# A change to a kernel

A Trainium2 kernel in raw Bass. Each change is traced through the code before it is run; then its result is given, and at the end why.

## The inputs

From the reference program:

~~~python
kernel_name = 'mk_seq_postln_d2_jaxref_r8_070d94'
~~~

The reference program's inputs, by name, type and shape:

~~~text
L0_attn_x: float32 [1, 2048, 128]
L0_attn_Wq: float32 [128, 1024]
L0_attn_Wk: float32 [128, 1024]
L0_attn_Wv: float32 [128, 1024]
L0_attn_Wo: float32 [1024, 128]
L0_attn_bo: float32 [128]
L0_ffn_W1: float32 [512, 128]
L0_ffn_b1: float32 [512]
L0_ffn_W2: float32 [128, 512]
L0_ffn_b2: float32 [128]
L1_attn_qkv_w: float32 [192, 128]
L1_attn_qkv_alpha: float32 [192, 1]
L1_attn_bias_q: float32 [1, 16, 1, 1]
L1_attn_bias_k: float32 [1, 16, 1, 1]
L1_attn_q_alpha: float32 [1, 16, 1, 1]
L1_attn_q_zp: float32 [1, 16, 1, 1]
L1_attn_k_alpha: float32 [1, 16, 1, 1]
L1_attn_k_zp: float32 [1, 16, 1, 1]
L1_attn_v_alpha: float32 [1, 16, 1, 1]
L1_attn_v_zp: float32 [1, 16, 1, 1]
L1_attn_attn_alpha: float32 [1, 16, 1, 1]
L1_attn_attn_zp: float32 [1, 16, 1, 1]
L1_attn_proj_w: float32 [128, 64]
L1_attn_proj_b: float32 [128]
L1_attn_proj_alpha: float32 [128, 1]
L1_ffn_Wg: float32 [128, 16]
L1_ffn_bg: float32 [16]
L1_ffn_W1: float32 [16, 128, 512]
L1_ffn_b1: float32 [16, 512]
L1_ffn_W2: float32 [16, 512, 128]
L1_ffn_b2: float32 [16, 128]
~~~

## The kernel

This version passes the check below. Parts that the changes do not touch are left out, as marked.

~~~python
from contextlib import ExitStack
import numpy as np
import concourse.bass as bass
from concourse import mybir
F32 = mybir.dt.float32
F16 = mybir.dt.float16
BF16 = mybir.dt.bfloat16
I32 = mybir.dt.int32
U32 = mybir.dt.uint32
ALU = mybir.AluOpType
ACT = mybir.ActivationFunctionType
AX = mybir.AxisListType.X
P = 128
S = 2048
D = 128
TILES = S // P
HEADS = 16
HD = 64
PAIRS = HEADS // 2
GROUPS = TILES // 4
RAW_MASK = -8e9
EXP_SCALE = 1.0 / 8.0
VW = 2 * HD + 1
VSTRIDE = VW + 1
ACC = 256
# ... lines 26 to 32 left out
        self.last = pair == 2 * group + 1
# ... lines 34 to 38 left out
NU = len(UNITS)
BODY = 2 * NU
# ... lines 41 to 75 left out
JOBS_PER_TRIP = 2 * sum(len(p) for p in PLAN)
# ... lines 77 to 80 left out
        self.before = index // 2 + (0 if trip is None else trip * (JOBS_PER_TRIP // 2))
        self.head = head
        self.side = head % 2
        self.kind = what[0]
# ... lines 85 to 101 left out
        steps, head, back = range(NU, BODY), 2, JOBS_PER_TRIP // 2
    else:
        steps, back = range(BODY), 0
# ... lines 105 to 110 left out
        def keep(name, shape, dt=F32):
            return kept.enter_context(nc.sbuf_tensor(name, shape, dt))
        def sb(name, shape, dt=F32):
            return ctx.enter_context(nc.sbuf_tensor(name, shape, dt))
        self.psum = kept.enter_context(nc.psum_tensor("psum", [P, 8, 512], F32))
        self.x = keep("x", [P, TILES, D])
        self.heads_out = keep("heads_out", [P, TILES, HEADS * HD])
        self.ident = keep("ident", [P, P])
# ... lines 119 to 150 left out
def setup(nc, m, ins, early, sem):
    wraw = [m.heads_out[:, t, :] for t in range(3)]
    loaded, consts, turned, ready = sem("loaded"), sem("consts"), sem("turned"), sem("ready")
    x_loaded = sem("x_loaded")
    cast, moved = sem("cast"), sem("moved")
    with nc.Block() as block:
# ... lines 157 to 167 left out
        def _(pool):
# ... lines 169 to 172 left out
            pool.affine_select(out=m.ident[:], in_=m.ident[:], compare_op=ALU.not_equal, fill=1.0,
                               base=0, pattern=[[-1, P]], channel_multiplier=1).then_inc(consts, 1)
            pool.affine_select(out=m.mask_ik[:], in_=m.mask_ik[:], compare_op=ALU.is_ge, fill=RAW_MASK,
                               base=0, pattern=[[-1, P]], channel_multiplier=1).then_inc(consts, 1)
            pool.affine_select(out=m.mask_ki[:], in_=m.mask_ki[:], compare_op=ALU.is_ge, fill=RAW_MASK,
                               base=0, pattern=[[1, P]], channel_multiplier=-1).then_inc(consts, 1)
# ... lines 179 to 221 left out
def attention(nc, m, sem):
# ... lines 223 to 229 left out
    exp_done = sem("exp_done")
# ... lines 231 to 241 left out
    with nc.Block() as block:
        @block.tensor
        def _(pe):
            def run(job):
                full, free = bank_full[job.bank], bank_free[job.bank]
# ... lines 247 to 288 left out
            def scores(trip, s):
# ... lines 290 to 294 left out
                if u.first:
                    job, back = shift_job(trip, head, u.group)
# ... lines 297 to 339 left out
        def _(act):
            def run(job):
                full, free = bank_full[job.bank], bank_free[job.bank]
                src = m.bank[job.bank]
# ... lines 344 to 369 left out
            def copy_acc(trip, s):
# ... lines 371 to 374 left out
                for b in range(2):
                    src = m.acc[b].rearrange("p (t n) -> p t n", n=ACC)[:, :, 0:VW]
# ... lines 377 to 393 left out
        def _(dve):
            def run(job):
                full, free = bank_full[job.bank], bank_free[job.bank]
                src = m.bank[job.bank]
# ... lines 398 to 472 left out
        def _(sp):
            def spread(heads, side):
                hi, lo = m.kq_hi, m.kq_lo
                for dst, src in ((m.k_hh[side][0:HD, :], hi[0:HD, :]), (m.q_hl[side][0:HD, :], hi[HD:P, :]),
                                 (m.k_hh[side][HD:P, :], hi[0:HD, :]), (m.q_hl[side][HD:P, :], lo[HD:P, :]),
                                 (m.k_l1[side][0:HD, :], lo[0:HD, :]), (m.q_hm[side][0:HD, :], hi[HD:P, :])):
                    sp.dma_start(dst, src).then_inc(kq_spread, 16)
            last = [j for j in jobs_of(None, None) if j.kind == "kq"][-2:]
            for j in last:
                sp.wait_ge(bank_free[j.bank], j.before + 1)
            spread(0, 0)
            with sp.Fori(0, PAIRS) as trip:
                for head in range(2):
                    for j in [j for j in jobs_of(trip, head * NU + LAST_KQ) if j.kind == "kq"]:
                        sp.wait_ge(bank_free[j.bank], j.before + 1)
                    spread(None, (head + 1) % 2)
ROUND = 12582912.0
EPS = 1e-5
FF = 512
FT = FF // P
Q1 = 64
H1 = 4
# ... lines 495 to 500 stand in the diff
          "L1_attn_q_zp", "L1_attn_k_zp", "L1_attn_v_zp", "L1_attn_attn_alpha", "L1_attn_attn_zp"]
BQ, BK, QA, KA, VA, QZ, KZ, VZ, AA, AZ = range(10)
class Chain:
    def __init__(self, engine, sem, base=0):
        self.engine, self.sem, self.base, self.count = engine, sem, base, 0
    def mark(self, instruction):
        instruction.then_inc(self.sem, 1)
        self.count += 1
    def wait(self):
        self.engine.wait_ge(self.sem, self.base + self.count)
    def step(self, instruction):
        self.mark(instruction)
        self.wait()
def moments(dve, c, stats, mv):
    c.mark(dve.tensor_tensor(mv[:, :, 0:2], stats[:, :, 1:3], stats[:, :, 4:6], ALU.add))
    c.step(dve.tensor_tensor(mv[:, :, 2:3], stats[:, :, 1:2], stats[:, :, 4:5], ALU.subtract))
    c.step(dve.scalar_tensor_tensor(mv[:, :, 3:4], mv[:, :, 2:3], 0.25, mv[:, :, 2:3], ALU.mult, ALU.mult))
    c.mark(dve.tensor_scalar(mv[:, :, 0:1], mv[:, :, 0:1], 0.5, None, ALU.mult))
    c.step(dve.scalar_tensor_tensor(mv[:, :, 1:2], mv[:, :, 1:2], 1.0 / D, mv[:, :, 3:4], ALU.mult, ALU.add))
class Tail:
    def __init__(self, nc, m, ctx):
        def sb(name, shape, dt=F32):
            return ctx.enter_context(nc.sbuf_tensor(name, shape, dt))
        self.nc = nc
        self.ew1 = sb("ew1", [P, SLOTS, FF])
        self.ew2 = sb("ew2", [P, SLOTS, FT, D])
        self.eb2 = sb("eb2", [P, EXPERTS, D])
        self.x2 = sb("x2", [P, TILES, D])
# ... lines 529 to 535 left out
        self.y1 = m.x
        self.free = m.heads_out[:].rearrange("p t n -> p (t n)")
# ... lines 538 to 540 left out
        self.pb_b = sb("pb_b", [P, D])
        self.bg_b = sb("bg_b", [P, EXPERTS])
# ... lines 543 to 545 left out
        self.sb = lambda name, shape, dt=F32: ctx.enter_context(self.nc.sbuf_tensor(name, shape, dt))
def load_expert(queue, t, ins, e):
    s = e % SLOTS
    queue.dma_start(t.ew1[:, s, :], ins["L1_ffn_W1"][e, :, :]).then_inc(t.w_loaded[s], 16)
    queue.dma_start(t.ew2[:, s, :, :], ins["L1_ffn_W2"][e, :, :].rearrange("(f p) n -> p f n", p=P))\
        .then_inc(t.w_loaded[s], 16)
def layer0_rest(nc, m, t, ins, early, sem):
    sb = t.sb
# ... lines 554 to 559 left out
    qkv = sb("qkv", [Q1, 3, D])
    qkv_a = sb("qkv_a", [Q1, 3, 1])
    qkv_ia = sb("qkv_ia", [Q1, 3, 1])
    qkv_q = sb("qkv_q", [Q1, 3, D], F16)
# ... lines 564 to 566 left out
    rounded = sb("rounded", [P, FF])
# ... lines 568 to 571 left out
    stats = sb("stats", [P, 4, 6])
    mv = sb("mv", [P, 4, 4])
    rstd = sb("rstd", [P, 4])
    dev = sb("dev", [P, 4])
# ... lines 576 to 589 left out
    loaded = sem("r_loaded")
    bo_loaded, b2_loaded, qkv_loaded = sem("bo_loaded"), sem("b2_loaded"), sem("qkv_loaded")
    xb_done = sem("xb_done")
    wo_hi_done, wo_lo_done = sem("wo_hi_done"), sem("wo_lo_done")
    sums_made, sums_added = sem("sums_made"), sem("sums_added")
# ... lines 595 to 601 stand in the diff
    ot_lo_first, ot_lo_done = sem("ot_lo_first"), sem("ot_lo_done")
    y_done, y_read = sem("y_done"), sem("y_read")
    def pair(name):
        return [sem(f"{name}0"), sem(f"{name}1")]
    dev_asked, dev_done = pair("dev_asked"), pair("dev_done")
# ... lines 607 to 611 left out
    up_lo_done, down_done = sem("up_lo_done"), sem("down_done")
    chain = sem("r_chain")
# ... lines 614 to 619 left out
    with nc.Block() as block:
        @block.sync
        def _(sp):
            with nc.allow_non_contiguous_dma("small parameters, once"):
                sp.dma_start(t.bo_b[:], ins["L0_attn_bo"].partition_broadcast(P)).then_inc(bo_loaded, 16)
                sp.dma_start(qkv[:], ins["L1_attn_qkv_w"].rearrange("(a p) n -> p a n", p=Q1)).then_inc(qkv_loaded, 16)
# ... lines 626 to 641 left out
        def _(pe):
# ... lines 643 to 687 left out
            def up_product(g, f):
                if f == 0:
                    pe.wait_ge(xt_done[0], g + 1)
                if f >= 2:
                    pe.wait_ge(up_done, g * FT + f - 1)
# ... lines 693 to 695 left out
            def down_product(g):
                pe.wait_ge(up_lo_done, (g + 1) * FT)
# ... lines 698 to 702 left out
                last.then_inc(down_done, 1)
# ... lines 704 to 712 left out
            pe.wait_ge(quantised, 1)
            for f in range(FT):
                pe.transpose(halves(up_bank[0])[:, f * P:(f + 1) * P], w1q[:, f * P:(f + 1) * P], m.ident16[:])
                last = pe.transpose(halves(up_bank[1])[:, f * P:(f + 1) * P], w2q[:, f * P:(f + 1) * P], m.ident16[:])
# ... lines 717 to 723 stand in the diff
            def step(g):
                ffn, norm, projection = g >= 0, g + 1 < GROUPS, g + 2 < GROUPS
                def half(j):
                    if projection:
                        if j < 8:
                            turn_o(g + 2, j)
                        if j > 1:
                            project(g + 2, j - 2)
                if ffn:
                    up_product(g, 0)
                    up_product(g, 1)
                half(0)
                if ffn:
                    up_product(g, 2)
                half(1)
                if ffn:
                    up_product(g, 3)
                half(2)
                half(3)
                if norm:
                    turn_x(g + 1, 0)
                half(4)
                if g > 0:
                    range_product(g - 1)
                if ffn:
                    if g == 0:
                        pe.wait_ge(w_placed, 2)
                    down_product(g)
                half(5)
                half(6)
                half(7)
                half(8)
                half(9)
                if ffn:
                    turn_x(g, 1)
                else:
                    turn_qkv()
# ... lines 761 to 764 left out
        def _(act):
# ... lines 766 to 779 left out
            def place_x(g, n):
                dst = x1t[g % 2][:] if n == 0 else t.x2t[:, :, g * G:(g + 1) * G]
# ... lines 782 to 793 left out
            def step(g):
                ffn, norm, projection = g >= 0, g + 1 < GROUPS, g + 2 < GROUPS
                def half(j):
                    if projection:
                        high_o(g + 2, j)
                if ffn:
                    relu(g, 0)
                    relu(g, 1)
                half(0)
                if norm:
                    deviation(g + 1, 0)
                if ffn:
                    relu(g, 2)
                half(1)
                if ffn:
                    relu(g, 3)
                if norm:
                    high_x(g + 1, 0)
                half(2)
                half(3)
                if norm:
                    place_x(g + 1, 0)
                half(4)
                half(5)
                if ffn:
                    deviation(g, 1)
                half(6)
                half(7)
                if ffn:
                    high_x(g, 1)
                    place_x(g, 1)
                else:
                    act.wait_ge(w_turned, 2)
                    act.activation(t.wkq1[:], halves(down_bank)[:, 0:3 * Q1], ACT.Copy).then_inc(w_placed, 1)
# ... lines 828 to 830 left out
        def _(dve):
# ... lines 832 to 836 left out
            dve.tensor_reduce(part[:, 1:2], m.ffn_w2[:], AX, ALU.add, apply_absolute_value=True).then_inc(sums_made, 1)
            dve.wait_ge(wo_hi_done, 1)
            dve.tensor_tensor(wo_lo[:], m.wo[:], wo_hi[:], ALU.subtract).then_inc(wo_lo_done, 1)
# ... lines 840 to 842 left out
            dve.reciprocal(inv_gamma[:], gamma[:])
            dve.reciprocal(qkv_ia[:], qkv_a[:]).then_inc(scale_made, 1)
            dve.wait_ge(bo_loaded, 16)
            for j in range(8):
                low_o(dve, 0, j).then_inc(ot_lo_first, 1)
                if j % 2:
# ... lines 849 to 854 stand in the diff
                c.wait()
                moments(dve, c, stats, mv)
                dve.tensor_scalar(rstd[:], mv[:, :, 1], EPS, None, ALU.add).then_inc(dev_asked[n], 1)
                dve.wait_ge(dev_done[n], g + 1)
                c.step(dve.reciprocal(rstd[:], dev[:]))
                for k in range(4):
                    last = dve.tensor_scalar(x[:, k, :], r[n][:, k, :], mv[:, k, 0:1], rstd[:, k:k + 1],
# ... lines 862 to 866 left out
                dve.tensor_tensor(x_lo[n][:], x, x_hi[n][:], ALU.subtract).then_inc(x_lo_done[n], 1)
            def extremes(g):
                dve.wait_ge(range_full, g + 1)
                c.mark(dve.tensor_reduce(t.ext[:, 0, g:g + 1], range_bank, AX, ALU.max))
                dve.tensor_reduce(t.ext[:, 1, g:g + 1], range_bank, AX, ALU.min).then_inc(range_read, 1)
            def step(g):
                if g + 1 < GROUPS:
                    n = g + 1
                    dve.wait_ge(y_done, n + 1)
                    dve.tensor_tensor(r[0][:], y_bank.rearrange("p (a n) -> p a n", n=D), m.x[:, n * 4:n * 4 + 4, :],
                                      ALU.add).then_inc(y_read, 1)
                    dve.wait_ge(y_read, n + 2)
                    norm(n, 0, x1[:])
                    dve.tensor_tensor(x1b[n % 2][:], x1[:], t.b2_b[:].unsqueeze(1).broadcast_to([P, 4, D]), ALU.add)\
                        .then_inc(x1b_done, 1)
                if g > 0:
                    extremes(g - 1)
                if g >= 0:
                    dve.wait_ge(down_done, g + 1)
                    dve.wait_ge(x1b_done, g + 1)
                    c.step(dve.tensor_tensor(r[1][:], down_bank.rearrange("p (a n) -> p a n", n=D), x1b[g % 2][:], ALU.add))
                    norm(g, 1, t.x2[:, g * 4:g * 4 + 4, :])
            dve.wait_ge(xb_done, GROUPS)
# ... lines 890 to 893 left out
            c.wait()
            dve.wait_ge(range_read, GROUPS)
# ... lines 896 to 898 left out
        def _(pool):
            pool.sem_inc(y_read, 1)
            pool.wait_ge(scale_made, 1)
            count = 0
            def step(i):
                nonlocal count
                i.then_inc(rounding, 1)
                count += 1
                pool.wait_ge(rounding, count)
            for k, (w, q) in enumerate(((m.ffn_w1[:].rearrange("p a n -> p (a n)"), w1q), (m.ffn_w2[:], w2q))):
                step(pool.tensor_scalar(rounded[:], w, inv_gamma[:, k:k + 1], ROUND, ALU.mult, ALU.add))
                step(pool.tensor_scalar(rounded[:], rounded[:], -ROUND, 1.0, ALU.add, ALU.min))
                last = pool.tensor_scalar(q[:], rounded[:], -1.0, None, ALU.max)
# ... lines 912 to 927 stand in the diff
            def step_of(g):
                ffn, projection = g >= 0, g + 2 < GROUPS
                def half(j):
                    if projection:
                        low_o(pool, g + 2, j).then_inc(ot_lo_done, 1)
                if ffn:
                    low_up(g, 0)
                    low_up(g, 1)
                half(0)
                if ffn:
                    low_up(g, 2)
                half(1)
                if ffn:
# ... lines 941 to 949 stand in the diff
def attention1_check(nc, m, t, sem):
    sb = t.sb
    v = sb("v_row", [1, 2, P])
# ... lines 953 to 960 stand in the diff
        def _(pe):
            for k in range(2):
                last = turn_rows(pe, m.psum[0:1, 4, k * P:(k + 1) * P], t.ext1[:, k:k + 1], m.ident[:])
            last.then_inc(full, 1)
        @block.vector
        def _(dve):
            c = Chain(dve, chain)
# ... lines 968 to 989 left out
            dve.tensor_scalar(small[:, 1, :], small[:, 0, :], -SCALE1, None, ALU.mult).then_inc(asked, 1)
# ... lines 991 to 993 left out
            c.step(dve.tensor_scalar(small[:, 4, :], t.row[:, AZ, :], ROUND, -ROUND, ALU.add, ALU.add))
            c.mark(dve.tensor_scalar(small[:, 5, :], small[:, 4, :], -128.0, None, ALU.is_ge))
            c.mark(dve.tensor_scalar(small[:, 6, :], small[:, 4, :], 127.0, None, ALU.is_le))
            c.wait()
            c.step(dve.tensor_tensor(small[:, 3, :], small[:, 3, :], small[:, 5, :], ALU.mult))
            c.step(dve.tensor_tensor(small[:, 3, :], small[:, 3, :], small[:, 6, :], ALU.mult))
            c.step(dve.tensor_reduce(small[:, 7, 0:1], small[:, 3, :], AX, ALU.min))
# ... lines 1001 to 1012 stand in the diff
            act.activation(small[:, 2, :], small[:, 1, :], ACT.Exp).then_inc(expd, 1)
def attention1_general(nc, m, t, sem):
    sb = t.sb
    qt = t.free[0:Q1, 0:3 * S].rearrange("p (a n) -> p a n", n=S)
# ... lines 1017 to 1035 left out
    pe_done, dve_done, act_done, pool_done = sem("g_pe"), sem("g_dve"), sem("g_act"), sem("g_pool")
# ... lines 1037 to 1041 left out
    with nc.Block() as block:
        @block.gpsimd
        def _(pool):
            taken = pool.value_load(t.bad[0:1, 0:1], min_val=0, max_val=1)
            with pool.If(taken):
                pool.memset(seln[:], 1.0).then_inc(pool_done, 1)
                pool.wait_ge(pool_done, 1)
                pool.affine_select(out=sel[:], in_=seln[:], compare_op=ALU.is_ge, fill=0.0, base=0,
                                   pattern=[[-H1, HEADS]], channel_multiplier=1).then_inc(pool_done, 1)
                pool.wait_ge(pool_done, 2)
                pool.affine_select(out=sel[:], in_=sel[:], compare_op=ALU.is_ge, fill=0.0, base=H1 - 1,
                                   pattern=[[H1, HEADS]], channel_multiplier=-1).then_inc(pool_done, 1)
# ... lines 1054 to 1113 left out
        def _(dve):
            taken = dve.value_load(t.bad[0:1, 0:1], min_val=0, max_val=1)
            with dve.If(taken):
# ... lines 1117 to 1159 left out
                with dve.Fori(0, HEADS) as h:
                    with dve.Fori(0, TILES) as i:
# ... lines 1162 to 1167 left out
                        dve.wait_ge(pe_done, p0 + 1)
                        c.step(dve.tensor_reduce(nmax[:], flat(0), AX, ALU.max, negate=True))
                        dve.wait_ge(act_done, h * TILES + i + 1)
# ... lines 1171 to 1175 left out
                        dve.wait_ge(pe_done, p0 + 2)
                        c.step(dve.tensor_copy(at[:], flat(4)))
                        dve.wait_ge(pe_done, p0 + 3)
# ... lines 1179 to 1181 left out
                with dve.Fori(0, TILES) as i:
                    p0 = HEADS * TILES * PE1 + PE0 + i * PE2
                    c = Chain(dve, dve_done, HEADS * TILES * DVE1 + DVE0 + i * DVE2)
                    c.step(dve.tensor_copy(oi[:], o1[:, bass.ds(i, 1), :].rearrange("p a n -> p (a n)")))
                    dve.wait_ge(pe_done, p0 + 1)
                    c.step(dve.tensor_copy(ot[:], m.psum[0:Q1, 0, 0:P]))
# ... lines 1188 to 1212 stand in the diff
    lm = sb("e_lm", [P, TILES, EXPERTS])
    ex = sb("e_ex", [P, TILES, EXPERTS])
    top = sb("e_top", [P, TILES, 8])
    topi = sb("e_topi", [P, TILES, 8], U32)
# ... lines 1217 to 1223 stand in the diff
    pos = sb("e_pos", [P, TILES])
    keep = sb("e_keep", [P, TILES])
# ... lines 1226 to 1306 stand in the diff
                    act.wait_ge(down_full, e - 1)
                for f in range(FT):
# ... lines 1309 to 1348 stand in the diff
                                     xet[:, e * P:(e + 1) * P], start=True, stop=True)
                last.then_inc(up_full, 1)
            def down(e):
                pe.wait_ge(up_done, e + 1)
                if e > 1:
                    pe.wait_ge(down_done, e - 1)
# ... lines 1355 to 1359 left out
            for e in range(1, EXPERTS):
                up(e)
                down(e - 1)
            down(EXPERTS - 1)
# ... lines 1364 to 1418 stand in the diff
          "L1_attn_q_zp", "L1_attn_k_alpha", "L1_attn_k_zp", "L1_attn_v_alpha", "L1_attn_v_zp",
          "L1_attn_attn_alpha", "L1_attn_attn_zp", "L1_attn_proj_w", "L1_attn_proj_b", "L1_attn_proj_alpha",
          "L1_ffn_Wg", "L1_ffn_bg", "L1_ffn_W1", "L1_ffn_b1", "L1_ffn_W2", "L1_ffn_b2"]
def build(nc, ins, out):
    with ExitStack() as kept:
        def sem(name):
            return kept.enter_context(nc.semaphore(name))
        with ExitStack() as ctx:
            m = Memory(nc, kept, ctx)
            early = sem("early")
            setup(nc, m, ins, early, sem)
            attention(nc, m, sem)
        t = Tail(nc, m, kept)
        t.w_loaded = [sem(f"w_loaded{i}") for i in range(SLOTS)]
        for phase in (lambda c: layer0_rest(nc, m, t, ins, early, sem), lambda c: attention1_check(nc, m, t, sem),
                      lambda c: attention1_general(nc, m, t, sem), lambda c: experts(nc, m, t, ins, out, sem)):
# ... lines 1435 to 1437 left out
def kernel(**inputs):
# ... lines 1439 to 1441 left out
    arrays, ins = {}, {}
    for name in INPUTS:
        a = np.ascontiguousarray(inputs[name])
        arrays[f"in_{name}"] = a
        ins[name] = nc.dram_tensor(f"in_{name}", a.shape, mybir.dt.from_np(a.dtype), kind="ExternalInput").ap()
# ... lines 1447 to 1450 left out
~~~

## The check

Each version is built for the chip and then run in the instruction-level simulator with its race detector on. The run must end, and the outputs must be finite and agree with the reference within bounds. A version can fail by a data race, a semaphore race, a deadlock, NaN or inf, wrong values, a read of memory that it has not written, or a refusal by the build. The simulator fills memory that was never written with NaN and refuses most reads of bytes that still belong to an earlier tile.

## Change 1, to the kernel above

~~~diff
--- before.py
+++ after.py
@@ -495,6 +495,8 @@
 SCALE1 = H1 ** -0.5
 EXPERTS = 16
 CAP = S // EXPERTS
+ROW = D + 1
+YE = 4
 SLOTS = 8
 G = 512
 PARAMS = ["L1_attn_bias_q", "L1_attn_bias_k", "L1_attn_q_alpha", "L1_attn_k_alpha", "L1_attn_v_alpha",
@@ -595,7 +597,7 @@
     prep = sem("r_prep")
     scale_made = sem("scale_made")
     rounding = sem("rounding")
-    quantised = sem("quantised")
+    quantised, qkv_quantised = sem("quantised"), sem("qkv_quantised")
     w_turned, w_placed = sem("w_turned"), sem("w_placed")
     o_turned = sem("o_turned")
     ot_hi_done = sem("ot_hi_done")
@@ -717,7 +719,7 @@
             last.then_inc(w_turned, 1)
             pe.wait_ge(w_placed, 1)
             def turn_qkv():
-                pe.wait_ge(quantised, 2)
+                pe.wait_ge(qkv_quantised, 1)
                 for k in range(3):
                     last = pe.transpose(halves(down_bank)[:, k * Q1:(k + 1) * Q1], qkv_q[:, k, :], m.ident16[0:Q1, 0:Q1])
                 last.then_inc(w_turned, 1)
@@ -849,6 +851,11 @@
                     x = m.x[:, j // 2 * 4:j // 2 * 4 + 4, :]
                     dve.tensor_tensor(x, x, t.bo_b[:].unsqueeze(1).broadcast_to([P, 4, D]), ALU.add).then_inc(xb_done, 1)
             c = Chain(dve, chain)
+            for k in range(3):
+                c.mark(dve.tensor_scalar(qkv[:, k, :], qkv[:, k, :], qkv_ia[:, k, :], -8.0, ALU.mult, ALU.max))
+            c.wait()
+            c.step(dve.tensor_scalar(qkv[:], qkv[:], 7.0, ROUND, ALU.min, ALU.add))
+            dve.tensor_scalar(qkv_q[:], qkv[:], -ROUND, None, ALU.add).then_inc(qkv_quantised, 1)
             def norm(g, n, x):
                 for k in range(4):
                     c.mark(dve.bn_stats(stats[:, k, :], r[n][:, k, :]))
@@ -912,16 +919,6 @@
                 if k == 0:
                     step(last)
             last.then_inc(quantised, 1)
-            pool.wait_ge(quantised, 1)
-            def quantise_qkv():
-                for k in range(3):
-                    w = rounded[0:Q1, k * D:(k + 1) * D]
-                    step(pool.tensor_scalar(w, qkv[:, k, :], qkv_ia[:, k, :], -8.0, ALU.mult, ALU.max))
-                    step(pool.tensor_scalar(w, w, 7.0, ROUND, ALU.min, ALU.add))
-                    last = pool.tensor_scalar(qkv_q[:, k, :], w, -ROUND, None, ALU.add)
-                    if k < 2:
-                        step(last)
-                last.then_inc(quantised, 1)
             def low_up(g, f):
                 pool.wait_ge(up_done, g * FT + f + 1)
                 pool.tensor_tensor(up_lo[:, f, :], up[:, f, :], up_hi[:, f, :], ALU.subtract).then_inc(up_lo_done, 1)
@@ -941,9 +938,7 @@
                     low_up(g, 3)
                 for j in range(2, 8):
                     half(j)
-            step_of(-1)
-            quantise_qkv()
-            for g in range(GROUPS):
+            for g in range(-1, GROUPS):
                 step_of(g)
 def turn_rows(pe, out, cols, ident):
     return pe.matmul(out, cols, ident, start=True, stop=True)
@@ -953,8 +948,10 @@
     mag = sb("mag", [1, 3, P])
     small = sb("small", [1, 8, HEADS])
     prm = sb("prm", [1, 8, HEADS])
-    zero_done, t.zeroed = sem("c_zero"), sem("c_zeroed")
-    t.rows_in = nc.dram_tensor("expert_rows", (S, D), F32, kind="Internal").ap()
+    empty = t.free[:, 0:TILES * ROW].rearrange("p (a n) -> p a n", n=ROW)
+    zero_done, filled = sem("c_zero"), sem("c_filled")
+    t.rows_in = nc.dram_tensor("expert_rows", (S, ROW), F32, kind="Internal").ap()
+    t.rows_out = nc.dram_tensor("expert_out", (S, D), F32, kind="Internal").ap()
     full, chain, asked, expd = (sem("c_full"), sem("c_chain"), sem("c_asked"), sem("c_exp"))
     with nc.Block() as block:
         @block.tensor
@@ -1001,12 +998,17 @@
             c.step(dve.tensor_scalar(t.bad[:], small[:, 7, 0:1], -1.0, 1.0, ALU.mult, ALU.add))
         @block.gpsimd
         def _(pool):
+            pool.memset(empty[:, :, 0:D], 0.0).then_inc(zero_done, 1)
+            pool.memset(empty[:, :, D:ROW].bitcast(I32), 2 * S).then_inc(zero_done, 1)
             pool.memset(t.y1[:], 0.0).then_inc(zero_done, 1)
+            pool.tensor_tensor(t.x2[:], t.x2[:], t.pb_b[:].unsqueeze(1).broadcast_to([P, TILES, D]),
+                               ALU.add).then_inc(zero_done, 1)
         @block.sync
         def _(sp):
-            sp.wait_ge(zero_done, 1)
-            sp.dma_start(t.rows_in.rearrange("(e c) d -> c e d", c=P), t.y1[:]).then_inc(t.zeroed, 16)
-            sp.wait_ge(t.zeroed, 16)
+            sp.wait_ge(zero_done, 2)
+            sp.dma_start(t.rows_in.rearrange("(e c) d -> c e d", c=P), empty[:]).then_inc(filled, 16)
+            sp.dma_start(t.rows_out.rearrange("(e c) d -> c e d", c=P), empty[:, :, 0:D]).then_inc(filled, 16)
+            sp.wait_ge(filled, 32)
         @block.scalar
         def _(act):
             act.wait_ge(asked, 1)
@@ -1188,25 +1190,15 @@
                     dve.wait_ge(pe_done, p0 + 2)
                     c.step(dve.tensor_copy(t.y1[:, bass.ds(i, 1), :].rearrange("p a n -> p (a n)"), m.psum[:, 1, 0:D]))
                     assert c.count == DVE2
-def norm_all(dve, c, r, x, stats, mv, var, dev, asked, devd, nth):
-    for k in range(TILES):
-        c.mark(dve.bn_stats(stats[:, k, :], r[:, k, :]))
-    c.wait()
-    moments(dve, c, stats, mv)
-    dve.tensor_scalar(var[:], mv[:, :, 1], EPS, None, ALU.add).then_inc(asked, 1)
-    dve.wait_ge(devd, nth)
-    c.step(dve.reciprocal(var[:], dev[:]))
-    for k in range(TILES):
-        c.mark(dve.tensor_scalar(x[:, k, :], r[:, k, :], mv[:, k, 0:1], var[:, k:k + 1], ALU.subtract, ALU.mult))
-    c.wait()
 def experts(nc, m, t, ins, out, sem):
     sb = t.sb
     r = sb("e_r", [P, TILES, D])
-    x3 = sb("e_x3", [P, TILES, D])
+    x3 = sb("e_x3", [P, TILES, ROW])
     stats = sb("e_stats", [P, TILES, 6])
     mv = sb("e_mv", [P, TILES, 4])
     var = sb("e_var", [P, TILES])
     dev = sb("e_dev", [P, TILES])
+    rstd = sb("e_rstd", [P, TILES])
     wg = sb("e_wg", [P, EXPERTS])
     x3t = t.free[:, 0:S]
     logit = sb("e_logit", [P, TILES, EXPERTS])
@@ -1217,7 +1209,7 @@
     idx = sb("e_idx", [P, TILES])
     iota = sb("e_iota", [P, EXPERTS])
     hot = sb("e_hot", [P, TILES, EXPERTS], BF16)
-    before = sb("e_before", [P, TILES, EXPERTS], BF16)
+    before = sb("e_before", [P, TILES + 1, EXPERTS], BF16)
     tri = sb("e_tri", [P, P], BF16)
     onesb = sb("e_onesb", [P, P], BF16)
     cnt = sb("e_cnt", [P, TILES, EXPERTS])
@@ -1226,81 +1218,97 @@
     gate = sb("e_gate", [P, TILES])
     slot = sb("e_slot", [P, TILES])
     slotu = sb("e_slotu", [P, TILES], U32)
-    xe = t.free[:, S:2 * S].rearrange("p (a n) -> p a n", n=D)
+    xe = sb("e_xe", [P, EXPERTS, ROW])
     xet = sb("e_xet", [P, EXPERTS * CAP])
-    w1 = [t.ew1[:, i, :] for i in range(SLOTS)]
-    w2 = [t.ew2[:, i, :, :] for i in range(SLOTS)]
     b1 = sb("e_b1", [P, EXPERTS, FT])
     b1r = sb("e_b1r", [EXPERTS, FF])
     h = [sb(f"e_h{i}", [P, FT, CAP]) for i in range(2)]
-    ye = [sb(f"e_ye{i}", [P, D]) for i in range(2)]
-    back = t.free[:, 2 * S:3 * S].rearrange("p (a n) -> p a n", n=D)
-    rows_in = t.rows_in
-    rows_out = nc.dram_tensor("expert_out", (S, D), F32, kind="Internal").ap()
-    chain, asked, devd, pe_done, act_done = sem("e_chain"), sem("e_asked"), sem("e_devd"), sem("e_pe"), sem("e_act")
-    loaded, consts, slots = sem("e_loaded"), sem("e_consts"), sem("e_slots")
-    scattered, gathered, turned = sem("e_scattered"), sem("e_gathered"), sem("e_turned")
-    xe_loaded = sem("e_xe")
+    ye = [sb(f"e_ye{i}", [P, D]) for i in range(YE)]
+    back = t.free[:, S:2 * S].rearrange("p (a n) -> p a n", n=D)
+    rows_in, rows_out = t.rows_in, t.rows_out
+    w1 = [t.ew1[:, i, :] for i in range(SLOTS)]
+    w2 = [t.ew2[:, i, :, :] for i in range(SLOTS)]
     w_loaded = t.w_loaded
+    loaded = sem("e_loaded")
+    consts = sem("e_consts")
+    chain = sem("e_chain")
+    asked, dev_done = sem("e_asked"), sem("e_dev_done")
+    x3_ready = sem("e_x3_ready")
+    x3_turned, x3_placed = sem("e_x3_turned"), sem("e_x3_placed")
+    logits_full = sem("e_logits_full")
+    lm_ready, exp_done = sem("e_lm_ready"), sem("e_exp_done")
+    hot_ready, counted = sem("e_hot_ready"), sem("e_counted")
+    slots_ready, scattered = sem("e_slots_ready"), sem("e_scattered")
+    b1_turned, b1_placed = sem("e_b1_turned"), sem("e_b1_placed")
+    xe_loaded = [sem(f"e_xe_loaded{b}") for b in range(4)]
+    xe_turned, xe_placed = sem("e_xe_turned"), sem("e_xe_placed")
     up_full, up_done, down_full, down_done = sem("e_upf"), sem("e_upd"), sem("e_dnf"), sem("e_dnd")
-    y_stored, back_zero, stored, copied = [sem("e_ys0"), sem("e_ys1")], sem("e_bz"), sem("e_stored"), sem("e_copied")
-    x3_ready, hot_ready, stored_ready = sem("e_x3r"), sem("e_hotr"), sem("e_storer")
-    def tile_rows(a):
-        return a.rearrange("(e c) d -> c e d", c=P)
+    y_sent = [sem(f"e_y_sent{i}") for i in range(YE)]
+    back_loaded = [sem(f"e_back_loaded{g}") for g in range(GROUPS)]
+    last_asked, last_dev = sem("e_last_asked"), sem("e_last_dev")
+    out_ready, stored = sem("e_out_ready"), sem("e_stored")
+    logit_bank = [m.psum[:, b, 0:4 * EXPERTS] for b in (4, 7)]
+    count_bank = [m.psum[:, b, 0:4 * EXPERTS] for b in (5, 6)]
+    def tiles(g):
+        return slice(4 * g, 4 * g + 4)
     with nc.Block() as block:
         @block.sync
         def _(sp):
             sp.dma_start(wg[:], ins["L1_ffn_Wg"]).then_inc(loaded, 16)
             sp.dma_start(b1r[:], ins["L1_ffn_b1"]).then_inc(loaded, 16)
             sp.wait_ge(scattered, 16 * TILES)
-            sp.dma_start(xe[:], tile_rows(rows_in)).then_inc(xe_loaded, 16)
-            for e in range(EXPERTS):
+            for b in range(4):
+                src = rows_in[4 * b * P:(4 * b + 4) * P, :].rearrange("(e c) d -> c e d", c=P)
+                sp.dma_start(xe[:, tiles(b), :], src).then_inc(xe_loaded[b], 16)
+            for e in range(EXPERTS - SLOTS):
                 sp.wait_ge(down_done, e + 1)
-                sp.dma_start(rows_out[e * P:(e + 1) * P, :], ye[e % 2][:]).then_inc(y_stored[e % 2], 16)
-                if e + SLOTS < EXPERTS:
-                    load_expert(sp, t, ins, e + SLOTS)
-            sp.wait_ge(stored_ready, 1)
-            sp.dma_start(out.rearrange("a (t p) d -> p (a t) d", p=P), x3[:]).then_inc(stored, 16)
-            sp.wait_ge(stored, 16)
+                load_expert(sp, t, ins, e + SLOTS)
+            for i in range(YE):
+                sp.wait_ge(y_sent[i], 16 * (EXPERTS // YE))
+            for g in range(GROUPS):
+                src = rows_out[4 * g * P:(4 * g + 4) * P, :].rearrange("(t p) d -> p t d", p=P)
+                sp.dma_start(back[:, tiles(g), :], src).then_inc(back_loaded[g], 16)
+            for g in range(GROUPS):
+                sp.wait_ge(out_ready, g + 1)
+                dst = out[:, 4 * g * P:(4 * g + 4) * P, :].rearrange("a (t p) d -> p (a t) d", p=P)
+                sp.dma_start(dst, r[:, tiles(g), :]).then_inc(stored, 16)
+            sp.wait_ge(stored, 16 * GROUPS)
         @block.gpsimd
         def _(pool):
-            k = 0
-            def step(i):
-                nonlocal k
-                i.then_inc(consts, 1)
-                k += 1
-                pool.wait_ge(consts, k)
-            step(pool.iota(iota[:], [[1, EXPERTS]], base=0, channel_multiplier=0, allow_small_or_imprecise_dtypes=True))
-            step(pool.memset(onesb[:], 1.0))
-            step(pool.affine_select(out=tri[:], in_=onesb[:], compare_op=ALU.is_ge, fill=0.0, base=0,
-                                    pattern=[[1, P]], channel_multiplier=-1))
-            pool.memset(back[:], 0.0).then_inc(back_zero, 1)
-            pool.wait_ge(slots, 1)
-            for k2 in range(TILES):
-                pool.indirect_dma_start(rows_in, bass.IndirectOffsetOnAxis(slotu[:, k2:k2 + 1], 0), x3[:, k2, :], None,
+            pool.iota(x3[:, :, D:D + 1].bitcast(I32), [[P, TILES], [1, 1]], base=0, channel_multiplier=1)\
+                .then_inc(consts, 1)
+            pool.memset(onesb[:], 1.0).then_inc(consts, 1)
+            pool.iota(iota[:], [[1, EXPERTS]], base=0, channel_multiplier=0,
+                      allow_small_or_imprecise_dtypes=True).then_inc(consts, 1)
+            pool.wait_ge(consts, 3)
+            pool.affine_select(out=tri[:], in_=onesb[:], compare_op=ALU.is_ge, fill=0.0, base=0,
+                               pattern=[[1, P]], channel_multiplier=-1).then_inc(consts, 1)
+            pool.wait_ge(consts, 4)
+            for k in range(TILES):
+                pool.wait_ge(slots_ready, k // 4 + 1)
+                pool.indirect_dma_start(rows_in, bass.IndirectOffsetOnAxis(slotu[:, k:k + 1], 0), x3[:, k, :], None,
                                         bounds_check=S - 1, oob_is_err=False).then_inc(scattered, 16)
-            for s in range(2):
-                pool.wait_ge(y_stored[s], 16 * (EXPERTS // 2))
-            pool.wait_ge(back_zero, 1)
-            for k2 in range(TILES):
-                pool.indirect_dma_start(back[:, k2, :], None, rows_out, bass.IndirectOffsetOnAxis(slotu[:, k2:k2 + 1], 0),
-                                        bounds_check=S - 1, oob_is_err=False).then_inc(gathered, 16)
+            for e in range(EXPERTS):
+                pool.wait_ge(down_done, e + 1)
+                pool.indirect_dma_start(rows_out, bass.IndirectOffsetOnAxis(xe[:, e, D:D + 1].bitcast(U32), 0),
+                                        ye[e % YE][:], None, bounds_check=S - 1, oob_is_err=False)\
+                    .then_inc(y_sent[e % YE], 16)
         @block.scalar
         def _(act):
             act.wait_ge(asked, 1)
-            act.activation(dev[:], var[:], ACT.Sqrt).then_inc(devd, 1)
+            act.activation(dev[:], var[:], ACT.Sqrt).then_inc(dev_done, 1)
+            act.wait_ge(b1_turned, 1)
+            act.activation(b1[:].rearrange("p e f -> p f e"), m.psum[:, 6, 0:FT * EXPERTS].rearrange("p (f e) -> p f e", e=EXPERTS),
+                           ACT.Copy).then_inc(b1_placed, 1)
+            for g in range(GROUPS):
+                act.wait_ge(x3_turned, g + 1)
+                act.activation(x3t[:, g * G:(g + 1) * G], m.psum[:, g, :], ACT.Copy).then_inc(x3_placed, 1)
+            act.wait_ge(lm_ready, GROUPS)
+            act.activation(ex[:], lm[:], ACT.Exp).then_inc(exp_done, 1)
             for b in range(4):
-                act.wait_ge(pe_done, b + 1)
-                act.activation(x3t[:, b * G:(b + 1) * G], m.psum[:, b, :], ACT.Copy).then_inc(act_done, 1)
-            act.wait_ge(asked, 2)
-            act.activation(ex[:], lm[:], ACT.Exp).then_inc(devd, 1)
-            for b in range(4):
-                act.wait_ge(turned, b + 1)
-                act.activation(xet[:, b * G:(b + 1) * G], m.psum[:, b, :], ACT.Copy).then_inc(copied, 1)
-            act.wait_ge(turned, 5)
-            act.activation(b1[:].rearrange("p e f -> p f e"), m.psum[:, 4, 0:FT * EXPERTS].rearrange("p (f e) -> p f e", e=EXPERTS),
-                           ACT.Copy).then_inc(copied, 1)
-            act.wait_ge(copied, 5)
+                act.wait_ge(xe_turned, b + 1)
+                act.activation(xet[:, b * G:(b + 1) * G], m.psum[:, b, :], ACT.Copy).then_inc(xe_placed, 1)
+            act.wait_ge(b1_placed, 1)
             for e in range(EXPERTS):
                 act.wait_ge(up_full, e + 1)
                 if e > 1:
@@ -1309,40 +1317,53 @@
                     last = act.activation(h[e % 2][:, f, :], m.psum[:, 4 + e % 2, f * P:(f + 1) * P], ACT.Relu,
                                           bias=b1[:, e, f:f + 1])
                 last.then_inc(up_done, 1)
-            act.wait_ge(asked, 3)
-            act.activation(dev[:], var[:], ACT.Sqrt).then_inc(devd, 1)
+            for g in range(GROUPS):
+                act.wait_ge(last_asked, g + 1)
+                act.activation(dev[:, tiles(g)], var[:, tiles(g)], ACT.Sqrt).then_inc(last_dev, 1)
         @block.tensor
         def _(pe):
-            pe.wait_ge(x3_ready, 1)
+            pe.wait_ge(loaded, 32)
+            for f in range(FT):
+                last = pe.transpose(m.psum[:, 6, f * EXPERTS:(f + 1) * EXPERTS], b1r[:, f * P:(f + 1) * P],
+                                    m.ident[0:EXPERTS, 0:EXPERTS])
+            last.then_inc(b1_turned, 1)
+            def turn(g):
+                pe.wait_ge(x3_ready, g + 1)
+                for k in range(4):
+                    last = pe.transpose(m.psum[:, g, k * P:(k + 1) * P], x3[:, 4 * g + k, 0:D], m.ident[:])
+                last.then_inc(x3_turned, 1)
+            def logits(g):
+                pe.wait_ge(x3_placed, g + 1)
+                for k in range(4 * g, 4 * g + 4):
+                    last = pe.matmul(logit_bank[g % 2][:, (k % 4) * EXPERTS:(k % 4 + 1) * EXPERTS], x3t[:, k * P:(k + 1) * P], wg[:],
+                                     start=True, stop=True)
+                last.then_inc(logits_full, 1)
+            def count(g):
+                pe.wait_ge(hot_ready, g + 1)
+                pe.matmul(count_bank[g % 2], tri[:], hot[:, tiles(g), :].rearrange("p a n -> p (a n)"), start=True, stop=False)
+                pe.matmul(count_bank[g % 2], onesb[:], before[:, tiles(g), :].rearrange("p a n -> p (a n)"),
+                          start=False, stop=True).then_inc(counted, 1)
+            pe.wait_ge(consts, 4)
+            turn(0)
+            turn(1)
+            logits(0)
+            for g in range(GROUPS):
+                if g + 2 < GROUPS:
+                    turn(g + 2)
+                if g + 1 < GROUPS:
+                    logits(g + 1)
+                count(g)
             for b in range(4):
+                pe.wait_ge(xe_loaded[b], 16)
                 for k in range(4):
-                    last = pe.transpose(m.psum[:, b, k * P:(k + 1) * P], x3[:, 4 * b + k, :], m.ident[:])
-                last.then_inc(pe_done, 1)
-            pe.wait_ge(loaded, 32)
-            for k in range(TILES):
-                pe.wait_ge(act_done, k // 4 + 1)
-                last = pe.matmul(m.psum[:, 4, k * EXPERTS:(k + 1) * EXPERTS], x3t[:, k * P:(k + 1) * P], wg[:],
-                                 start=True, stop=True)
-            last.then_inc(pe_done, 1)
-            pe.wait_ge(hot_ready, 1)
-            pe.wait_ge(consts, 3)
-            pe.matmul(m.psum[:, 5, 0:TILES * EXPERTS], tri[:], hot[:].rearrange("p a n -> p (a n)"), start=True, stop=False)
-            pe.matmul(m.psum[:, 5, 0:TILES * EXPERTS], onesb[:], before[:].rearrange("p a n -> p (a n)"),
-                      start=False, stop=True).then_inc(pe_done, 1)
-            pe.wait_ge(xe_loaded, 16)
-            for b in range(4):
-                for k in range(4):
-                    last = pe.transpose(m.psum[:, b, k * P:(k + 1) * P], xe[:, 4 * b + k, :], m.ident[:])
-                last.then_inc(turned, 1)
-            pe.wait_ge(slots, 1)
-            for f in range(FT):
-                last = pe.transpose(m.psum[:, 4, f * EXPERTS:(f + 1) * EXPERTS], b1r[:, f * P:(f + 1) * P],
-                                    m.ident[0:EXPERTS, 0:EXPERTS])
-            last.then_inc(turned, 1)
-            pe.wait_ge(copied, 5)
+                    last = pe.transpose(m.psum[:, b, k * P:(k + 1) * P], xe[:, 4 * b + k, 0:D], m.ident[:])
+                last.then_inc(xe_turned, 1)
+            pe.wait_ge(slots_ready, GROUPS)
             def up(e):
                 if e > 1:
                     pe.wait_ge(up_done, e - 1)
+                if e % 4 == 0:
+                    pe.wait_ge(xe_placed, e // 4 + 1)
                 pe.wait_ge(w_loaded[e % SLOTS], 32 * (e // SLOTS + 1))
                 for f in range(FT):
                     last = pe.matmul(m.psum[:, 4 + e % 2, f * P:(f + 1) * P], w1[e % SLOTS][:, f * P:(f + 1) * P],
@@ -1364,55 +1385,95 @@
         @block.vector
         def _(dve):
             c = Chain(dve, chain)
-            c.step(dve.tensor_tensor(r[:], t.x2[:], t.y1[:], ALU.add))
-            c.step(dve.tensor_tensor(r[:], r[:], t.pb_b[:].unsqueeze(1).broadcast_to([P, TILES, D]), ALU.add))
-            norm_all(dve, c, r, x3, stats, mv, var, dev, asked, devd, 1)
-            dve.tensor_copy(pos[:], var[:]).then_inc(x3_ready, 1)
-            dve.wait_ge(pe_done, 5)
-            c.step(dve.tensor_tensor(logit[:], m.psum[:, 4, 0:TILES * EXPERTS].rearrange("p (a n) -> p a n", n=EXPERTS),
-                                     t.bg_b[:].unsqueeze(1).broadcast_to([P, TILES, EXPERTS]), ALU.add))
-            for k in range(TILES):
-                c.mark(dve.max(top[:, k, :], logit[:, k, :]))
-            c.wait()
-            for k in range(TILES):
-                c.mark(dve.max_index(topi[:, k, :], top[:, k, :], logit[:, k, :]))
-            dve.tensor_tensor(lm[:], logit[:], top[:, :, 0:1].broadcast_to([P, TILES, EXPERTS]), ALU.subtract)\
-                .then_inc(asked, 1)
-            c.wait()
-            c.step(dve.tensor_copy(idx[:], topi[:, :, 0]))
-            dve.wait_ge(consts, 3)
-            c.step(dve.tensor_tensor(hot[:], iota[:].unsqueeze(1).broadcast_to([P, TILES, EXPERTS]),
-                                     idx[:].unsqueeze(2).broadcast_to([P, TILES, EXPERTS]), ALU.is_equal))
+            for g in range(GROUPS):
+                c.step(dve.tensor_tensor(r[:, tiles(g), :], t.x2[:, tiles(g), :], t.y1[:, tiles(g), :], ALU.add))
+                for k in range(4 * g, 4 * g + 4):
+                    c.mark(dve.bn_stats(stats[:, k, :], r[:, k, :]))
             c.step(dve.memset(before[:, 0, :], 0.0))
-            for k in range(1, TILES):
-                ins_ = dve.tensor_tensor(before[:, k, :], before[:, k - 1, :], hot[:, k - 1, :], ALU.add)
-                if k < TILES - 1:
-                    c.step(ins_)
-            ins_.then_inc(hot_ready, 1)
-            dve.wait_ge(devd, 2)
+            moments(dve, c, stats, mv)
+            dve.tensor_scalar(var[:], mv[:, :, 1], EPS, None, ALU.add).then_inc(asked, 1)
+            dve.wait_ge(dev_done, 1)
+            c.step(dve.reciprocal(rstd[:], dev[:]))
+            def normed(g):
+                for k in range(4 * g, 4 * g + 4):
+                    last = dve.tensor_scalar(x3[:, k, 0:D], r[:, k, :], mv[:, k, 0:1], rstd[:, k:k + 1],
+                                             ALU.subtract, ALU.mult)
+                last.then_inc(x3_ready, 1)
+            def choose(g):
+                s = tiles(g)
+                dve.wait_ge(logits_full, g + 1)
+                c.step(dve.tensor_tensor(logit[:, s, :], logit_bank[g % 2].rearrange("p (a n) -> p a n", n=EXPERTS),
+                                         t.bg_b[:].unsqueeze(1).broadcast_to([P, 4, EXPERTS]), ALU.add))
+                for k in range(4 * g, 4 * g + 4):
+                    c.mark(dve.max(top[:, k, :], logit[:, k, :]))
+                c.wait()
+                for k in range(4 * g, 4 * g + 4):
+                    c.mark(dve.max_index(topi[:, k, :], top[:, k, :], logit[:, k, :]))
+                dve.tensor_tensor(lm[:, s, :], logit[:, s, :], top[:, s, 0:1].broadcast_to([P, 4, EXPERTS]),
+                                  ALU.subtract).then_inc(lm_ready, 1)
+                c.wait()
+                c.step(dve.tensor_copy(idx[:, s], topi[:, s, 0]))
+                c.step(dve.tensor_tensor(hot[:, s, :], iota[:].unsqueeze(1).broadcast_to([P, 4, EXPERTS]),
+                                         idx[:, s].unsqueeze(2).broadcast_to([P, 4, EXPERTS]), ALU.is_equal))
+                for k in range(4 * g + 1, 4 * g + 5):
+                    last = dve.tensor_tensor(before[:, k, :], before[:, k - 1, :], hot[:, k - 1, :], ALU.add)
+                    if k < 4 * g + 4:
+                        c.step(last)
+                last.then_inc(hot_ready, 1)
+                if g + 1 < GROUPS:
+                    dve.wait_ge(hot_ready, g + 1)
+            def place(g):
+                s = tiles(g)
+                dve.wait_ge(counted, g + 1)
+                c.step(dve.tensor_tensor(cnt[:, s, :], count_bank[g % 2].rearrange("p (a n) -> p a n", n=EXPERTS), hot[:, s, :], ALU.mult))
+                c.step(dve.tensor_reduce(pos[:, s], cnt[:, s, :], AX, ALU.add))
+                c.mark(dve.tensor_scalar(keep[:, s], pos[:, s], float(CAP), None, ALU.is_le))
+                c.step(dve.tensor_scalar(slot[:, s], idx[:, s], float(CAP), 2.0 * S - 1.0, ALU.mult, ALU.add))
+                c.step(dve.tensor_tensor(slot[:, s], slot[:, s], pos[:, s], ALU.add))
+                c.step(dve.scalar_tensor_tensor(slot[:, s], keep[:, s], -2.0 * S, slot[:, s], ALU.mult, ALU.add))
+                dve.tensor_copy(slotu[:, s], slot[:, s]).then_inc(slots_ready, 1)
+            dve.wait_ge(consts, 4)
+            normed(0)
+            normed(1)
+            choose(0)
+            for g in range(GROUPS):
+                if g + 2 < GROUPS:
+                    normed(g + 2)
+                if g + 1 < GROUPS:
+                    choose(g + 1)
+                place(g)
+            dve.wait_ge(exp_done, 1)
             c.step(dve.tensor_reduce(gate[:], ex[:], AX, ALU.add))
             c.step(dve.reciprocal(gate[:], gate[:]))
-            dve.wait_ge(pe_done, 6)
-            c.step(dve.tensor_tensor(cnt[:], m.psum[:, 5, 0:TILES * EXPERTS].rearrange("p (a n) -> p a n", n=EXPERTS),
-                                     hot[:], ALU.mult))
-            c.step(dve.tensor_reduce(pos[:], cnt[:], AX, ALU.add))
-            c.step(dve.tensor_scalar(keep[:], pos[:], float(CAP), None, ALU.is_le))
             c.step(dve.tensor_tensor(gate[:], gate[:], keep[:], ALU.mult))
-            c.step(dve.tensor_scalar(slot[:], idx[:], float(CAP), -1.0, ALU.mult, ALU.add))
-            c.step(dve.tensor_tensor(slot[:], slot[:], pos[:], ALU.add))
-            c.step(dve.tensor_scalar(keep[:], keep[:], -2.0 * S, 2.0 * S, ALU.mult, ALU.add))
-            c.step(dve.tensor_tensor(slot[:], slot[:], keep[:], ALU.add))
-            dve.tensor_copy(slotu[:], slot[:]).then_inc(slots, 1)
             for e in range(EXPERTS):
                 dve.wait_ge(down_full, e + 1)
-                if e > 1:
-                    dve.wait_ge(y_stored[e % 2], 16 * (e // 2))
-                dve.tensor_tensor(ye[e % 2][:], m.psum[:, 6 + e % 2, 0:D], t.eb2[:, e, :], ALU.add).then_inc(down_done, 1)
-            dve.wait_ge(gathered, 16 * TILES)
-            c.step(dve.tensor_tensor(back[:], back[:], gate[:].unsqueeze(2).broadcast_to([P, TILES, D]), ALU.mult))
-            c.step(dve.tensor_tensor(r[:], x3[:], back[:], ALU.add))
-            norm_all(dve, c, r, x3, stats, mv, var, dev, asked, devd, 3)
-            dve.tensor_copy(pos[:], var[:]).then_inc(stored_ready, 1)
+                if e >= YE:
+                    dve.wait_ge(y_sent[e % YE], 16 * (e // YE))
+                dve.tensor_tensor(ye[e % YE][:], m.psum[:, 6 + e % 2, 0:D], t.eb2[:, e, :], ALU.add).then_inc(down_done, 1)
+            def last_norm(g):
+                dve.wait_ge(back_loaded[g], 16)
+                for k in range(4 * g, 4 * g + 4):
+                    c.mark(dve.scalar_tensor_tensor(r[:, k, :], back[:, k, :], gate[:, k:k + 1], x3[:, k, 0:D],
+                                                    ALU.mult, ALU.add))
+                c.wait()
+                for k in range(4 * g, 4 * g + 4):
+                    c.mark(dve.bn_stats(stats[:, k, :], r[:, k, :]))
+                c.wait()
+                moments(dve, c, stats[:, tiles(g), :], mv[:, tiles(g), :])
+                dve.tensor_scalar(var[:, tiles(g)], mv[:, tiles(g), 1], EPS, None, ALU.add).then_inc(last_asked, 1)
+            def finish(g):
+                dve.wait_ge(last_dev, g + 1)
+                c.step(dve.reciprocal(rstd[:, tiles(g)], dev[:, tiles(g)]))
+                for k in range(4 * g, 4 * g + 4):
+                    last = dve.tensor_scalar(r[:, k, :], r[:, k, :], mv[:, k, 0:1], rstd[:, k:k + 1],
+                                             ALU.subtract, ALU.mult)
+                last.then_inc(out_ready, 1)
+            last_norm(0)
+            for g in range(GROUPS):
+                if g + 1 < GROUPS:
+                    last_norm(g + 1)
+                finish(g)
 INPUTS = ["L0_attn_x", "L0_attn_Wq", "L0_attn_Wk", "L0_attn_Wv", "L0_attn_Wo", "L0_attn_bo",
           "L0_ffn_W1", "L0_ffn_b1", "L0_ffn_W2", "L0_ffn_b2",
           "L1_attn_qkv_w", "L1_attn_qkv_alpha", "L1_attn_bias_q", "L1_attn_bias_k", "L1_attn_q_alpha",
~~~

### Trace

1. Hunks in order.
- Constants: `ROW` = 129, `YE` = 4.
- New semaphore `qkv_quantised`; `turn_qkv` waits on it.
- qkv quantisation moves from GpSimd (scratch `rounded`) to VectorE, in place on `qkv`.
- GpSimd loop becomes `range(-1, GROUPS)`; `pool.wait_ge(quantised, 1)` goes.
- `attention1_check`: `empty` in `t.free`, DRAM `rows_in` (S,129) and `rows_out`, semaphore `filled`, four Pool instructions, `x2 += pb_b`.
- `norm_all` removed; `x3`, `xe` get 129 columns, `before` 17 rows, new `rstd`, four `ye`.
- `experts`: per-group pipeline, `logit_bank` 4/7, `count_bank` 5/6, b1 transposes in bank 6, scatter of `ye` into `rows_out`, output from `r`.

2. qkv on VectorE. Is `qkv_ia` read straight after its writer? `dve.reciprocal(qkv_ia[:], qkv_a[:]).then_inc(scale_made, 1)` is on the same engine, and VectorE never waits on `scale_made` in the printed lines. The Trainium skill, VectorE: DVE Perf Modes, warns that a same-engine read-after-write needs a semaphore. Between the two lie eight `low_o` and four `xb_done` adds. The `low_o` instructions wait on other engines whose progress may carry the order, but their body is left out. The wait on `qkv_loaded` is also left out. This stays open and carries no verdict. Inside the block: three marks, `c.wait()`, a step, then the cast to F16; `pe.wait_ge(qkv_quantised, 1)` orders `turn_qkv`.

3. Removed `pool.wait_ge(quantised, 1)`. It guarded reuse of `rounded` by `quantise_qkv`, which is gone. `quantised` now ends at 1, which is what `pe.wait_ge(quantised, 1)` asks for.

4. `zero_done`. Four increments: memset of columns 0..127, memset of column 128, memset `y1`, add to `x2`. `sp.wait_ge(zero_done, 2)` means the first two. All four come from one engine and touch disjoint bytes; an instruction completes only when all eight cores finish, and each core takes its share in order, so value 2 follows both `empty` memsets. `empty` spans 2064 columns of `t.free`. Both DMAs go on `filled`, waited at the full 32. `x2 += pb_b` could race with a read of `x2` in this block; the printed readers use `t.ext1` and `t.row`, the rest is left out.

5. PSUM banks in `experts`. TensorE order: b1 transposes (bank 6), turn0, turn1, logits0, turn2, logits1, count0, turn3, logits2, count1, logits3, count2, count3. VectorE order: normed0, normed1, choose0, normed2, choose1, place0, normed3, choose2, place1, choose3, place2, place3.
- Bank 6: ScalarE copies b1 out, count1 rewrites it. count1 follows logits2's `x3_placed` ≥ 3, incremented by ScalarE copies issued after the b1 copy on its strict FIFO queue. Ordered by a later completion.
- Bank 4: logits2 overwrites what choose0 read. count0's `hot_ready` ≥ 1 precedes it, and choose0's read was a `c.step`.
- Bank 7: logits3 follows count1's `hot_ready` ≥ 2, after choose1's read.
- Bank 5: count2 waits `hot_ready` ≥ 3, from choose2, issued after place0's stepped read.
- Bank 6: count3 waits 4, from choose3, after place1.
- Banks 0–3: the `xe` transposes follow logits3's `x3_placed` ≥ 4.
- up/down use banks 4–7 after `pe.wait_ge(slots_ready, GROUPS)`, past place3.
No bank is held by two engines.

6. VectorE chain. First norm: each group steps its add, marks four `bn_stats`; `c.step(dve.memset(before[:, 0, :], 0.0))` waits for all before `moments`. `before`: choose(g) writes rows 4g+1..4g+4, at g=3 rows 13..16, inside 17 rows. The last row carries `hot_ready`, and `dve.wait_ge(hot_ready, g + 1)` guards its read in choose(g+1). count(g) reads rows 4g..4g+3, all complete by then. `keep` is marked and covered by the next step's wait. `lm` write carries `lm_ready`; ScalarE waits 4.

7. Slot values. slot = idx·128 + 4095 + pos − 4096·keep. Kept: idx·128 + pos − 1, in 0..2047. Dropped: at least 4224, above `bounds_check=S - 1`, skipped. Column 128 of `x3` holds 128k + p as int32, the token index of the layout `(t p)`; `dve.wait_ge(consts, 4)` and the Pool's own wait precede use. Unused slots keep 4096 and are skipped on the way back. Dropped tokens read the zero rows of `rows_out`, times gate 0. Small integers seen as fp32 are finite. Kept indices are unique.

8. DRAM order. `scattered` is waited at 256, each `xe_loaded[b]` at 16. Does the Pool read `xe[:, e, D:D + 1]` after its load? It waits `down_done` ≥ e+1, behind down(e), up(e), `xe_placed` ≥ e//4+1, `xe_turned`, `xe_loaded`. The chain of completions closes it. Does the scatter read `x3` after normed? `slots_ready` descends from `x3_ready` through TensorE. `back` occupies columns 2048..4095 of `t.free`, fully written by four DMAs, disjoint from `x3t`.

9. `y_sent`. Slot i receives experts i, i+4, i+8, i+12. At e=4 VectorE waits `y_sent[0]` ≥ 16, at e=15 `y_sent[3]` ≥ 48. The next DMA on a slot is issued only after `down_done` ≥ e+1, which follows that wait, so one DMA is in flight per semaphore. SP waits 64 on each before loading `back`.

10. Expert weights. SP loads e+8 after `down_done` ≥ e+1 for e = 0..7, as slot e is finished; `w_loaded` reaches 64 for up(8..15). No cycle: SP's `y_sent` waits come after these loads.

11. Last norm. last_norm(g+1) precedes finish(g); `last_asked` and `last_dev` count 1..4 on disjoint slices. `r` rewrite versus normed reads: long ordered through `x3_ready`. `var`, `dev` reuse is ordered through `dev_done` and `last_asked`. `moments` leaves `mv[..., 0:1]` covered by its final step. SP stores `r` after `out_ready`, waits 64.

12. Space. Kept: `x` 8192, `heads_out` 65536, `ew1` 16384, `ew2` 16384, `eb2` 8192, `x2` 8192, 122880 bytes plus other tensors. Growth in `experts`: `xe` 8256, `ye` 1024, small rest, about 9.2 KiB; phase total near 47 KiB. The full total cannot be formed; the printed part is near 170 KiB of about 208. Semaphores grow by roughly twenty.

13. Legality. GpSimd touches SBUF only; the indirect DMAs are on GpSimd; column 128 is 4-byte aligned; DMA rows are contiguous runs of 512 or 516 bytes. The offset operand is a [P,1] uint32 view.

14. Weighing. No printed line gives a certain fault. Open points: the same-engine read of `qkv_ia` in step 2, whose deciding lines are left out, and the in-place `x2` update. The riskiest new printed access is count1 overwriting bank 6 after the b1 copy, closed by `pe.wait_ge(x3_placed, g + 1)` in logits2. The forecast is a pass, with a data race at `qkv_ia` the main alternative.

Verdict before the run: it passes the check (chance of passing: 62 in 100).

### Result

The version passed the check.

## Why change 1 passed

A near version read memory that it had not written, or went out of bounds:

~~~text
RuntimeError: Attempt to read data for sbuf tensor e_x3 (id: 133) accessed memory that's potentially conflicting with
  - v1 (line 114, 
~~~

From that version to this one (the hunks that bear on the fault; 4 others are left out):

~~~diff
--- before.py
+++ after.py
@@ -496,5 +496,5 @@
 EXPERTS = 16
 CAP = S // EXPERTS
-ROW = D + 2
+ROW = D + 1
 YE = 4
 SLOTS = 8
~~~

The tightest place is the scatter `pool.indirect_dma_start(rows_in, ..., x3[:, k, :], ...)`, which reads every column of `x3`, shaped `[P, TILES, ROW]`. Two printed writers fill it. `normed` writes `x3[:, k, 0:D]`, columns 0 to 127, and `pool.iota(x3[:, :, D:D + 1].bitcast(I32), ...)` writes column 128. With `ROW = D + 1` the row has 129 columns, so both writers together cover it. `pool.wait_ge(consts, 4)` and `pool.wait_ge(slots_ready, k // 4 + 1)` put them before the read.

The near version had `ROW = D + 2`. Column 129 of `e_x3` then has no writer, while `empty` stays complete because its memset spans `D:ROW`. The message names a read of `e_x3` that conflicts with `v1`, likely a tensor of an earlier phase whose bytes `e_x3` took over. It does not name the reader, which is likely the scatter, the one printed read of `x3` beyond `0:D`.

The deciding rule comes from the check and the message: the simulator refuses most reads of bytes that still belong to an earlier tile. No compute instruction consumes the spare column, so harm on a chip is doubtful (not run). The simulator pass settles nothing about the chip.

The trace in hindsight. The forecast was right. Steps 7 and 8 decided it by saying what column 128 holds and ordering the scatter after `normed`, but they never added the writers up against the 129 columns of `x3[:, k, :]`. Step 14 instead called bank 6 the riskiest printed access and a race at `qkv_ia` the main alternative.

Step 12 is false at "Semaphores grow by roughly twenty": `experts` goes from 24 to 39, and `qkv_quantised` makes 16. Its "near 47 KiB" recounts to 49376 bytes.

Steps 2 and 4 rested on left-out lines: `low_o`, the `qkv_loaded` wait and the readers of `x2`. The run reported no race on `qkv_ia` or `x2`, which settles both doubts for the simulator only.

To carry over. When a change widens a row to carry an index column and a DMA moves the whole row with `[:, k, :]`, list the column ranges of all writers under that tensor's name and check that they add up to the declared width.
